# A change to a kernel

A Trainium2 kernel in raw Bass. Each change is traced through the code before it is run; then its result is given, and at the end why.

## The inputs

From the reference program:

~~~python
kernel_name = 'mk_adj_preln_d4_adj_256_8db07b'
~~~

The reference program's inputs, by name, type and shape:

~~~text
x: float32 [128, 64, 256]
adj: float32 [64, 64]
L0_gnn_Wg0: float32 [256, 256]
L0_gnn_bg0: float32 [256]
L0_gnn_Wg1: float32 [256, 256]
L0_gnn_bg1: float32 [256]
L0_gnn_Wih: float32 [4, 1024, 256]
L0_gnn_Whh: float32 [4, 1024, 256]
L0_gnn_bih: float32 [4, 1024]
L0_gnn_bhh: float32 [4, 1024]
L1_gnn_W_lin: float32 [256, 256]
L1_gnn_W_val: float32 [256, 256]
L1_gnn_a: float32 [4, 64]
L1_gnn_W_out: float32 [256, 256]
L1_gnn_src: int32 [512]
L1_gnn_dst: int32 [512]
L2_gnn_W1: float32 [512, 256]
L2_gnn_b1: float32 [512]
L2_gnn_g1: float32 [512]
L2_gnn_be1: float32 [512]
L2_gnn_W2: float32 [256, 512]
L2_gnn_b2: float32 [256]
L2_gnn_g2: float32 [256]
L2_gnn_be2: float32 [256]
L3_gnn_W: float32 [256, 256]
L3_gnn_a: float32 [512, 1]
~~~

## The kernel

This version passes the check below. Parts that the changes do not touch are left out, as marked.

~~~python
from contextlib import ExitStack
import concourse.bass as bass
from concourse import mybir
F32 = mybir.dt.float32
F32R = mybir.dt.float32r
I32 = mybir.dt.int32
ALU = mybir.AluOpType
ACT = mybir.ActivationFunctionType
AX = mybir.AxisListType
P = 128
BATCH, NODES, D = 128, 64, 256
ROWS = BATCH * NODES
# ... lines 13 to 15 left out
GROWS = GT * P
NG = ROWS // GROWS
# ... lines 18 to 20 left out
SKIPS = 4
SPILLS = 4
HID2 = 512
KH = HID2 // P
EPS = 1e-5
# ... lines 26 to 33 left out
def wait(eng, sem, value):
    if isinstance(value, int) and value <= 0:
        return
    eng.wait_ge(sem, value)
def f32(ap):
    return ap.bitcast(F32)
# ... lines 40 to 49 left out
    def sb(name, shape, dt=F32):
        at = -(-nc.sbuf_base // 32) * 32
        gap = -at % LINE // 4
        if gap:
            ctx.enter_context(nc.sbuf_tensor(name + "_gap", [P, gap], F32))
        return ctx.enter_context(nc.sbuf_tensor(name, shape, dt))
# ... lines 56 to 77 left out
class Late:
    ROWS_AT, CONSTS_AT, RANK_AT = 212864, 212352, 208256
    OPEN_AT, OPEN_END = 162304, 179712
    def __init__(self, core, a):
        nc = core.nc
        self.a = a
        sb = Placed(nc, self.ROWS_AT)
        self.x = [sb(f"l_x{b}", [P, GT, D]) for b in range(2)]
        self.w = [sb(f"l_w{b}", [P, KD, GROWS]) for b in range(2)]
        sb = Placed(nc, self.CONSTS_AT)
# ... lines 88 to 93 left out
        sb = Placed(nc, self.RANK_AT)
        self.own, self.other = sb("l_own", [P, GROWS]), sb("l_other", [P, GROWS])
        sb = Placed(nc, self.ROWS_AT)
# ... lines 97 to 103 left out
        sb = Placed(nc, self.OPEN_AT)
        self.w1_hi, self.w1_lo = sb("l_w1_hi", [P, KD, HID2], F32R), sb("l_w1_lo", [P, KD, HID2], F32R)
        self.xn, self.h, self.hat2 = sb("l_xn", [P, GT, D]), sb("l_h", [P, GT, D]), sb("l_hat2", [P, P])
        self.st, self.mv = sb("l_st", [P, GT, 6]), sb("l_mv", [P, GT, 2])
        self.ve, self.rs = sb("l_ve", [P, GT]), sb("l_rs", [P, GT])
        assert sb.at == self.OPEN_END
        self.opened = {n: core.sem("d_" + n) for n in "stats var_eps rstd_ready normed h_done hat_ready w1_hi_ready w1_ready".split()}
# ... lines 111 to 114 left out
        self.var_eps, self.rstd = core.sem("l_var_eps"), core.sem("l_rstd")
# ... lines 116 to 119 left out
        sb = Placed(core.nc, at)
# ... lines 121 to 129 left out
        self.late = late
        sb = Placed(core.nc, place["both"])
# ... lines 132 to 136 left out
        sb = Placed(core.nc, at + self.BYTES, 32)
# ... lines 138 to 148 left out
        sb = Placed(core.nc, at + self.BYTES + 4 * NODES * NODES, 32)
# ... lines 150 to 174 left out
    def __init__(self, eng, sem, n=0):
        self.eng, self.sem, self.n = eng, sem, n
# ... lines 177 to 180 left out
def gcn_phase(core, x, w, bg, adj_t, HT, wih, lstm_first):
    nc = core.nc
    NB = 4
    NI = NG // NB
    STAGES = 4
    with ExitStack() as ctx:
        sb, ps = allocator(nc, ctx)
# ... lines 188 to 197 left out
        mhalf = sb("a_mhalf", [P, GT])
        xt = [sb(f"a_xt{b}", [P, GT, D])[:, :, :] for b in range(NB)]
        st = [sb(f"a_st{b}", [P, GT, 6]) for b in range(NB)]
        mv = [sb(f"a_mv{b}", [P, GT, 2]) for b in range(NB)]
        ve = [sb(f"a_ve{b}", [P, GT]) for b in range(NB)]
        rstd = [sb(f"a_rstd{b}", [P, GT]) for b in range(NB)]
# ... lines 204 to 210 left out
        raw, first_hi, first_lo, first_rows = lstm_first
# ... lines 212 to 215 left out
        var_eps, rstd_ready, normed = core.sem("a_var_eps"), core.sem("a_rstd"), core.sem("a_normed")
        mm_done, hi_done, lo_done = core.sem("a_mm"), core.sem("a_hi"), core.sem("a_lo")
# ... lines 218 to 229 left out
        with nc.Block() as block:
            @block.sync
            def _(sp):
# ... lines 233 to 243 left out
                def body(it):
                    for b in range(NB):
                        sp.wait_ge(hi_done, half(it, 0, b))
# ... lines 247 to 249 left out
            def _(pool):
                nc.gpsimd.memset(adj_raw[:, :], 0.0).then_inc(zeroed, 1)
                nc.gpsimd.memset(mhalf[:, :], -0.5).then_inc(zeroed, 1)
# ... lines 253 to 256 left out
                def body(it):
                    for b in range(NB):
                        pool.wait_ge(var_eps, n(it, b))
                        wait(pool, normed, n(it, b) - NB)
                        nc.gpsimd.tensor_tensor(rstd[b][:, :], ve[b][:, :], mhalf[:, :], ALU.pow).then_inc(rstd_ready, 1)
                peeled(pool, NI, body)
            @block.vector
            def _(dve):
# ... lines 265 to 271 left out
                def moment(it, b):
# ... lines 273 to 279 left out
                    V.tensor_tensor(ve[b][:, :], ve[b][:, :], mv[b][:, :, 1], ALU.add).then_inc(var_eps, 1)
# ... lines 281 to 286 left out
                def lo_halves(it, s, b):
                    dve.wait_ge(hi_done, half(it, s, b))
                    if s == 1:
                        V.tensor_tensor(hT_lo[b][:, :, :], pV[b], f32(hT_hi[b][:, :, :]), ALU.subtract).then_inc(lo_done, 1)
                    else:
                        V.scalar_tensor_tensor(out=hT_lo[b][:, :, :], in0=pV[b], scalar=0.0, in1=f32(hT_hi[b][:, :, :]),
                                               op0=ALU.max, op1=ALU.subtract).then_inc(lo_done, 1)
                def row_sums():
# ... lines 295 to 298 left out
                    V.tensor_tensor(sums[lo_rows, :], pS[lo_rows], f32(sums[lo_rows, :]), ALU.subtract).then_inc(w_ready, 1)
                def weights():
# ... lines 301 to 308 left out
                    V.tensor_tensor(b_first[HI1, :], b_raw[HI1, 0, :], f32(b_first[HI1, :]), ALU.subtract).then_inc(w_ready, 1)
                    V.tensor_tensor(b_second[LO0, :], b_raw[HI0, 1, :], f32(b_second[HI0, :]), ALU.subtract).then_inc(w_ready, 1)
# ... lines 311 to 346 left out
            def _(act):
                def hi_of_rows(it, b):
                    act.wait_ge(normed, n(it, b))
                    wait(act, mm_done, mm(it - 1, 0, b))
                    nc.scalar.activation(xr[b][:, :, :], xt[b], ACT.Relu).then_inc(hi_done, 1)
                def body(it):
                    more = not (isinstance(it, int) and it == NI - 1)
                    for s in range(1, STAGES):
                        for b in range(NB):
                            act.wait_ge(mm_done, mm(it, s - 1, b))
                            if s == 1:
                                nc.scalar.activation(hT_hi[b][:, :, :], pV[b], ACT.Copy).then_inc(hi_done, 1)
                            elif s == 2:
                                nc.scalar.activation(hT_hi[b][:, :, :], pV[b], ACT.Relu).then_inc(hi_done, 1)
                            else:
                                nc.scalar.activation(u[b][:, :, :], pU[b], ACT.Copy).then_inc(hi_done, 1)
# ... lines 363 to 365 left out
                    for b in range(NB):
                        act.wait_ge(mm_done, mm(it, STAGES - 1, b))
                        nc.scalar.activation(HTg[:, :, NB * it + b, :], pV[b], ACT.Relu).then_inc(out_done, 1)
# ... lines 369 to 372 left out
            def _(pe):
# ... lines 374 to 378 left out
                def halves_ready(it, s, b):
                    pe.wait_ge(hi_done, half(it, s, b))
                    pe.wait_ge(lo_done, low(it, s, b))
                def neighbours(it, s, b, rows):
                    pe.wait_ge(hi_done, half(it, s, b))
# ... lines 384 to 420 left out
        sb = Placed(core.nc, Late.ROWS_AT)
# ... lines 422 to 427 left out
def lstm_phase(core, wih, whh, bih, bhh, HT, first, spill, spilled, x, tables, late):
    nc = core.nc
    NC4 = 4 * D
    I, F, G, O = range(4)
    SIG = {I: ACT.Sigmoid, F: ACT.Sigmoid, G: ACT.Tanh, O: ACT.Sigmoid}
    with ExitStack() as ctx:
        sb, ps = allocator(nc, ctx)
# ... lines 435 to 438 left out
        bias = sb("b_bias", [P, SKIPS, 8])
# ... lines 440 to 503 left out
        with nc.Block() as block:
            @block.sync
            def _(sp):
                sp.dma_start(bias[:, :, :], bih).then_inc(bias_in, 16)
# ... lines 508 to 563 left out
            def _(act):
                act.wait_ge(bias_ready, 1)
                for plan in plans:
                    def body(it, plan=plan):
                        for t in range(plan.p):
                            for b in range(2):
                                for s in range(2):
                                    wait(act, h_ready, plan.unit(it, t, b, s) - 1)
                                    for i, g in enumerate(plan.order(t)):
                                        act.wait_ge(gate_mm, plan.gate(it, t, b, s) + i + 1)
                                        nc.scalar.activation(gate[s][:, g, 0:plan.n], pG[s][:, g, 0:plan.n], SIG[g],
                                                             bias=bias[:, plan.p - 1, 2 * g + s:2 * g + s + 1])\
# ... lines 576 to 584 left out
            def _(pool):
                for plan in plans[1:]:
                    def body(it, plan=plan):
                        for t in range(1, plan.p):
                            for b in range(2):
                                for s in range(2):
                                    pool.wait_ge(gate_act, plan.gate(it, t, b, s) + 2)
                                    nc.gpsimd.tensor_tensor(gate[s][:, I, 0:plan.n], gate[s][:, I, 0:plan.n],
                                                            gate[s][:, G, 0:plan.n], ALU.mult).then_inc(ig_ready, 1)
# ... lines 594 to 600 left out
                    nc.gpsimd.tensor_tensor(tables.dcol[:, :], tables.deg[:, :], tables.mh[:, :], ALU.pow).then_inc(tables.root_ready, 1)
                    body(1)
            @block.vector
            def _(dve):
# ... lines 605 to 649 left out
                def degrees():
# ... lines 651 to 656 left out
                    V.tensor_reduce(tables.deg[:, :], tables.an[:, :], AX.X, ALU.add).then_inc(tables.deg_ready, 1)
# ... lines 658 to 711 left out
                nc.vector.tensor_tensor(bias[:, :, :], bias[:, :, :], bias2[:, :, :], ALU.add).then_inc(bias_ready, 1)
                for plan in plans:
                    n, T = plan.n, plan.p
                    after = plans[plan.p] if plan.p < SKIPS else None
                    def body(it, end=False, plan=plan, after=after, n=n, T=T):
                        for t in range(T):
                            for b in range(2):
                                for s in range(2):
# ... lines 720 to 732 left out
                                    if t == 0:
                                        dve.wait_ge(gate_act, g0 + 2)
                                        nc.vector.tensor_tensor(c, gate[s][:, I, 0:n], gate[s][:, G, 0:n],
                                                                ALU.mult).then_inc(cell_ready, 1)
                                    else:
                                        dve.wait_ge(gate_act, g0 + 3)
                                        nc.vector.tensor_tensor(c, gate[s][:, F, 0:n], c, ALU.mult).then_inc(fc_ready, 1)
                                        dve.wait_ge(fc_ready, plan.later(it, t, b, s) + 1)
                                        dve.wait_ge(ig_ready, plan.later(it, t, b, s) + 1)
                                        nc.vector.tensor_tensor(c, c, gate[s][:, I, 0:n], ALU.add).then_inc(cell_ready, 1)
                                    dve.wait_ge(gate_act, g0 + ng)
                                    dve.wait_ge(tanh_ready, un + 1)
                                    if t == T - 1:
                                        nc.vector.tensor_tensor(plan.windows(it, b, s, t), plan.flat(gate[s][:, O, :]),
                                                                plan.flat(tc[s][:, :]), ALU.mult).then_inc(h_ready, 1)
                                    else:
                                        nc.vector.tensor_tensor(tc[s][:, 0:n], gate[s][:, O, 0:n], tc[s][:, 0:n],
                                                                ALU.mult).then_inc(h_ready, 1)
# ... lines 751 to 778 left out
def edge_attention(core, x, x2, tables, h_rows, spilled, pairs, late):
# ... lines 780 to 787 left out
    with ExitStack() as ctx:
        sb, ps = allocator(nc, ctx)
        tab = tables.tab
        by_dst = sb("c_by_dst", [P, NODES, NODES])
        mhalf, unused = sb("c_mhalf", [P, GT]), sb("c_unused", [P, 1])
        xt, hst, landed = late.x, late.w, late.landed
        st, mv, ve, rstd = sb("c_st", [P, GT, 6]), sb("c_mv", [P, GT, 2]), sb("c_ve", [P, GT]), sb("c_rstd", [P, GT])
# ... lines 795 to 825 left out
        sem = {n: core.sem("c_" + n) for n in names}
# ... lines 827 to 841 left out
        with nc.Block() as block:
            @block.sync
            def _(sp):
# ... lines 845 to 854 left out
                def fetch(q, h):
                    G, b = NJ * q + h // KD, h % NR
                    wait(sp, x1_moved[b], 32 * ((NH // NR) * q + h // NR))
                    sp.wait_ge(x1_out[G % 2 if isinstance(G, int) else (h // KD) % 2], 16 * (NJ // 2 * q + h // KD // 2 + 1))
                    sp.dma_start(x1[b][:, :, :], halves_of(G, h)).then_inc(x1_moved[b], 16)
                def body(q, last=False):
# ... lines 861 to 869 left out
                    if last:
                        sp.wait_ge(sem["t2"], NG)
                        for b in range(2):
                            sp.wait_ge(x1_out[b], 16 * NG // 2)
# ... lines 874 to 899 left out
            def _(pool):
                nc.gpsimd.memset(mhalf[:, :], -0.5).then_inc(sem["half_set"], 1)
                nc.gpsimd.memset(lin[:, :], 0.0).then_inc(sem["half_set"], 1)
                pool.wait_ge(sem["half_set"], 2)
                def normalise(q, m):
                    G = NJ * q + m
                    pool.wait_ge(sem["var_eps"], G + 1)
                    nc.gpsimd.tensor_tensor(rstd[:, :], ve[:, :], mhalf[:, :], ALU.pow).then_inc(sem["rstd_ready"], 1)
# ... lines 908 to 910 left out
                    nc.gpsimd.tensor_tensor(xn[:, NT:, :], xt[m % 2][:, NT:, :],
                                            mv[:, NT:, 0:1].to_broadcast(shape), ALU.subtract).then_inc(sem["rstd_ready"], 1)
                    pool.wait_ge(sem["rstd_ready"], 2 * G + 2)
                    nc.gpsimd.tensor_tensor(xn[:, NT:, :], xn[:, NT:, :], rstd[:, NT:].unsqueeze(2).to_broadcast(shape),
                                            ALU.mult).then_inc(sem["normed"], 1)
                def make_pairs(first, end):
                    for n in range(first, end):
                        c, half = n // 2, slice(n % 2 * NODES // 2, (n % 2 + 1) * NODES // 2)
                        shape = [P, NODES // 2, NODES]
                        nc.gpsimd.tensor_tensor(pairs[:, c, :].rearrange("p (i j) -> p i j", j=NODES)[:, half, :],
                                                tab["src"][:, c, half].unsqueeze(2).to_broadcast(shape),
                                                tab["dst"][:, c, :].unsqueeze(1).to_broadcast(shape),
                                                ALU.mult).then_inc(sem["pairs_made"], 1)
# ... lines 924 to 939 left out
                pool.wait_ge(late.opened["var_eps"], 1)
                nc.gpsimd.tensor_tensor(late.rs[:, :], late.ve[:, :], mhalf[:, :], ALU.pow).then_inc(late.opened["rstd_ready"], 1)
# ... lines 942 to 1161 left out
            def _(act):
                def hi_halves(q, m):
                    act.wait_ge(sem["t2"], NJ * q + m + 1)
                    nc.scalar.activation(hT_hi[m % 2][:, :, :], pT[:, :, :], ACT.Relu).then_inc(sem["h_hi"], 1)
# ... lines 1166 to 1174 left out
                def relu(q, m, i):
                    for k in range(KD):
                        act.wait_ge(sem["z_mm"], KD * (QG * q + GG * m + i) + k + 1)
                        nc.scalar.activation(relu_rows[i % RB][:, k, :], pZ[i % 2][:, k, :], ACT.Relu).then_inc(sem["r_done"], 1)
# ... lines 1179 to 1238 left out
                nc.scalar.activation(late.h[:, :, :], late.xn[:, :, :], ACT.Relu).then_inc(late.opened["h_done"], 1)
            @block.vector
            def _(dve):
                V = nc.vector
                def add_x(q, m):
                    G = NJ * q + m
                    dve.wait_ge(sem["t1"], G + 1)
                    V.tensor_tensor(xt[m % 2][:, :, :], pTr, xt[m % 2][:, :, :], ALU.add).then_inc(sem["x1_done"], 1)
# ... lines 1247 to 1254 left out
                def moments(q, m):
# ... lines 1256 to 1263 left out
                    V.tensor_tensor(ve[:, :], ve[:, :], mv[:, :, 1], ALU.add).then_inc(sem["var_eps"], 1)
# ... lines 1265 to 1272 left out
                def lo_halves(q, m):
                    dve.wait_ge(sem["h_hi"], NJ * q + m + 1)
                    V.scalar_tensor_tensor(out=hT_lo[m % 2][:, :, :], in0=pT[:, :, :], scalar=0.0,
                                           in1=f32(hT_hi[m % 2][:, :, :]), op0=ALU.max, op1=ALU.subtract).then_inc(sem["h_lo"], 1)
# ... lines 1277 to 1314 left out
                def lo_of_attention(q):
                    dve.wait_ge(sem["at_hi"], q + 1)
                    V.tensor_tensor(weights[1][:, :, :].rearrange("p c s -> p (c s)"), pT[:, 0, :],
                                    f32(weights[0][:, :, :].rearrange("p c s -> p (c s)")), ALU.subtract).then_inc(sem["at_lo"], 1)
                def share(q, n):
# ... lines 1320 to 1322 left out
                    V.tensor_reduce(total[:, nodes], rows, AX.X, ALU.add).then_inc(sem["soft"], 1)
# ... lines 1324 to 1328 left out
                    V.tensor_tensor(full[:, n * EDGES:(n + 1) * EDGES].rearrange("p (i j) -> p i j", j=NODES), rows,
                                    inv[:, nodes].unsqueeze(2).to_broadcast([P, IF, NODES]), ALU.mult).then_inc(sem["full_done"], 1)
# ... lines 1331 to 1359 left out
                def body(q, last=False):
# ... lines 1361 to 1368 left out
                    def lo_of_sums(h):
                        dve.wait_ge(sem["y_hi"], NH * q + h + 1)
                        V.tensor_tensor(by_graph(yT_lo[h % 2]), pYT[h % 2].rearrange("p g (a c) -> p g a c", c=NODES),
                                        by_graph(f32(yT_hi[h % 2])), ALU.subtract).then_inc(sem["y_lo"], 1)
                    def add_out(h):
# ... lines 1374 to 1376 left out
                        V.tensor_tensor(part, pO[h % 2], part, ALU.add).then_inc(sem["x2_done"], 1)
# ... lines 1378 to 1413 left out
                def first_hat():
                    dve.wait_ge(opened["stats"], 2)
                    V.tensor_tensor(late.ve[:, :], late.ve[:, :], late.mv[:, :, 1], ALU.add).then_inc(opened["var_eps"], 1)
# ... lines 1417 to 1419 left out
                def first_rows(at, end):
                    dve.wait_ge(opened["rstd_ready"], 1)
                    for t in range(at, end):
                        last = V.tensor_scalar(late.xn[:, t, :], late.x[0][:, t, :], late.mv[:, t, 0:1], late.rs[:, t:t + 1],
                                               ALU.subtract, ALU.mult)
# ... lines 1425 to 1429 left out
                def low_weights(k):
                    dve.wait_ge(opened["w1_hi_ready"], k + 1)
                    V.tensor_tensor(late.w1_lo[:, k, :], late.w[0][:, k, :], f32(late.w1_hi[:, k, :]), ALU.subtract)\
# ... lines 1433 to 1438 left out
                def edge_rows():
                    V.tensor_tensor(tab["both"][:, :], oh_s, oh_d, ALU.add)
                    dve.wait_ge(tables.products, CHOSEN)
                    V.tensor_tensor(picked, pZ[0][0:NODES, 0, :], oh_d[0:NODES, :], ALU.mult).then_inc(tables.made, 1)
                    V.scalar_tensor_tensor(out=late.hat[:, :], in0=tables.an_t2[:, :], scalar=tables.dcol[:, 0:1],
                                           in1=pE[:, 0:NODES], op0=ALU.mult, op1=ALU.mult).then_inc(tables.made, 1)
                def edge_cuts():
# ... lines 1446 to 1448 left out
                    link(V.tensor_scalar(tab["cut"][:, :], tab["cut"][:, :], 1.0, BIG, ALU.subtract, ALU.mult))
                def edge_weight():
                    dve.wait_ge(tables.products, WEIGHED)
                    V.tensor_scalar(weight, pZ[0][:, 1, :], LOG_EPS, None, ALU.add).then_inc(tables.made, 1)
# ... lines 1453 to 1485 left out
        sb, _ = allocator(core.nc, ctx)
        sb("t_tables", [P, Tables.BYTES // 4])
        edge_attention(core, x, x2, tables, h_rows, spilled, pairs, late)
def conv_first(core, x2, H1, st1, mv1, W2, mhalf, late):
    nc = core.nc
    NI = NG // 2
    with ExitStack() as ctx:
        sb, ps = allocator(nc, ctx)
# ... lines 1494 to 1498 left out
        w1_hi, w1_lo, hat, st, mv, ve, rstd = late.w1_hi, late.w1_lo, late.hat2, late.st, late.mv, late.ve, late.rs
# ... lines 1500 to 1503 left out
        pW = ps("d_pW", [P, KH, GROWS])
        names = "half_set step agg_mm g_hi_done g_lo_done w1_mm h1_done".split()
        sem = {n: core.sem("d_" + n) for n in names}
        sem.update(late.opened)
        H1g = H1.rearrange("p k (g c) -> p k g c", c=GROWS)
        with nc.Block() as block:
# ... lines 1510 to 1519 left out
            def _(pool):
                nc.gpsimd.memset(mhalf[:, :], -0.5).then_inc(sem["half_set"], 1)
                pool.wait_ge(sem["half_set"], 1)
                def root(g):
                    pool.wait_ge(sem["var_eps"], g + 1)
                    nc.gpsimd.tensor_tensor(rstd[:, :], ve[:, :], mhalf[:, :], ALU.pow).then_inc(sem["rstd_ready"], 1)
                with pool.Fori(1, NG) as g:
                    root(g)
            @block.tensor
            def _(pe):
                pe.wait_ge(sem["hat_ready"], 1 + TILE_GRAPHS)
                def body(it):
                    for b in range(2):
                        g = 2 * it + b
                        aggregate(g, b)
                        if isinstance(g, int) and g == 1:
                            pe.wait_ge(sem["w1_ready"], KD)
                        if not (isinstance(g, int) and g == 0):
# ... lines 1538 to 1546 left out
                def first(g, b):
                    pe.wait_ge(sem["g_hi_done"], g + 1)
                    pe.wait_ge(sem["g_lo_done"], g + 1)
                    for m in range(KH):
                        wait(pe, sem["h1_done"], KH * (g - 1) + m + 1)
# ... lines 1552 to 1557 left out
                first(NG - 1, 1)
            @block.scalar
            def _(act):
                act.wait_ge(late.cols_in, 16 * len(late.cols))
                def keep(g, first, end):
                    for m in range(first, end):
                        act.wait_ge(sem["w1_mm"], KH * g + m + 1)
                        nc.scalar.activation(H1g[:, m, g, :], pW[:, m, :], ACT.Identity, bias=b1[:, m:m + 1])\
                            .then_inc(sem["h1_done"], 1)
                def relu(g, b):
                    act.wait_ge(sem["normed"], g + 1)
                    wait(act, sem["agg_mm"], g - 1)
                    nc.scalar.activation(h[b][:, :, :], xn[b][:, :, :], ACT.Relu).then_inc(sem["h_done"], 1)
                def body(it):
                    for b in range(2):
# ... lines 1573 to 1575 left out
                        if not (isinstance(g, int) and g == 0):
                            keep(g - 1, 0, KH // 2)
                        if not (isinstance(g, int) and g == NG - 1):
                            relu(g + 1, 1 - b)
                        if not (isinstance(g, int) and g == 0):
                            keep(g - 1, KH // 2, KH)
                both_ends(act, NI, body)
                keep(NG - 1, 0, KH)
            @block.vector
            def _(dve):
                V = nc.vector
                link = Chain(dve, sem["step"])
                def moments(g, b):
# ... lines 1589 to 1594 left out
                    V.memset(ve[:, :], EPS)
                    for t in range(GT):
                        last = V.bn_aggr(mv[:, t, :], st[:, t, :])
                    last.then_inc(sem["stats"], 1)
                    dve.wait_ge(sem["stats"], 2 * g + 2)
                    V.tensor_tensor(ve[:, :], ve[:, :], mv[:, :, 1], ALU.add).then_inc(sem["var_eps"], 1)
                def normalise(g, b):
                    dve.wait_ge(sem["rstd_ready"], g + 1)
                    if not (isinstance(g, int) and g < 2):
                        dve.wait_ge(sem["h_done"], g - 1)
                    for t in range(GT):
                        last = V.tensor_scalar(xn[b][:, t, :], xt[b][:, t, :], mv[:, t, 0:1], rstd[:, t:t + 1],
                                               ALU.subtract, ALU.mult)
                    last.then_inc(sem["normed"], 1)
                def measure(g, m):
                    dve.wait_ge(sem["h1_done"], KH * g + m + 1)
                    return V.bn_stats(st1[:, m, g, :], H1g[:, m, g, :])
                link = Chain(dve, sem["step"])
                def split_w2():
                    hi, lo = W2
                    link(V.tensor_copy(hi[:, :, :], w2))
                    link(V.tensor_tensor(lo[:, :, :], w2, f32(hi[:, :, :]), ALU.subtract))
                moments(1, 1)
                def body(it):
                    for b in range(2):
                        g = 2 * it + b
                        if not (isinstance(g, int) and g == NG - 1):
                            normalise(g + 1, 1 - b)
                        if not (isinstance(g, int) and g < 2):
                            for m in range(KH):
                                measure(g - 2, m)
                        dve.wait_ge(sem["g_hi_done"], g + 1)
                        V.tensor_tensor(g_lo[b][:, :, :], pA[b][:, :, :], f32(g_hi[b][:, :, :]), ALU.subtract)\
                            .then_inc(sem["g_lo_done"], 1)
                        if not (isinstance(g, int) and g >= NG - 2):
                            moments(g + 2, b)
                        if isinstance(g, int) and g == NG - 2:
                            split_w2()
                both_ends(dve, NI, body)
                for m in range(KH):
                    measure(NG - 2, m)
# ... lines 1636 to 1641 stand in the diff
def conv_second(core, a, x2, H1, mv, st2, mv2, W2, mhalf, late):
    nc = core.nc
    NI = NG // 2
    with ExitStack() as ctx:
# ... lines 1646 to 1652 stand in the diff
        r_lo = [sb(f"f_rlo{b}", [P, KH, GROWS], F32R) for b in range(2)]
        pO = [ps(f"f_pO{b}", [P, KD, GROWS]) for b in range(2)]
        names = "consts cleared folds halves first_relu first_lo step affine_ready relu_done hi_done lo_done o_mm o_done last_mm last_o".split()
        sem = {n: core.sem("f_" + n) for n in names}
        H1g = H1.rearrange("p k (g c) -> p k g c", c=GROWS)
        loads = [(late.w_raw[:, :, :], a["w3"]), (late.a_row[:, :, :], a["a3"].rearrange("p (h d) -> p h d", h=2)),
                 (late.ident[:, :], a["ident"])]
        for g in range(TILE_GRAPHS):
            loads.append((late.adj2[g * NODES:(g + 1) * NODES, :], a["adj"]))
        _, again, _ = row_buffers(H1)
        CLEARED = 7
        with nc.Block() as block:
            @block.sync
# ... lines 1666 to 1678 stand in the diff
                nc.gpsimd.memset(late.own[S2:S2 + 1, :], 1.0).then_inc(sem["cleared"], 1)
                nc.gpsimd.memset(late.other[S1:S1 + 1, :], 1.0).then_inc(sem["cleared"], 1)
                pool.wait_ge(sem["cleared"], CLEARED)
                pool.wait_ge(sem["consts"], 16 * len(loads))
                for i in range(2):
                    wait(pool, sem["folds"], i)
                    nc.gpsimd.tensor_tensor(late.prod[:, :, :], late.w_raw[:, :, :],
                                            late.a_row[:, i, :].unsqueeze(1).to_broadcast([P, KD, D]), ALU.mult).then_inc(sem["cleared"], 1)
                pool.wait_ge(sem["halves"], 1)
                nc.gpsimd.tensor_tensor(late.w_lo[:, :, :], late.w_raw[:, :, :], f32(late.w_hi[:, :, :]), ALU.subtract)
            @block.vector
            def _(dve):
# ... lines 1691 to 1706 stand in the diff
                    dve.wait_ge(sem["o_done"], g + 1)
# ... lines 1708 to 1725 stand in the diff
                def last_weights():
                    pair = slice(S1, 2 * S2, S2)
                    dve.wait_ge(sem["cleared"], CLEARED)
                    dve.wait_ge(sem["folds"], 2)
                    link(V.tensor_copy(late.wa_hi[:, :, pair], late.wa[:, :, :]))
                    V.tensor_tensor(late.wa_lo[:, :, pair], late.wa[:, :, :], f32(late.wa_hi[:, :, pair]), ALU.subtract)
                    for h in range(TILE_GRAPHS):
                        rows = slice(h * NODES, (h + 1) * NODES)
                        V.tensor_scalar(late.mask[rows, :, rows], late.adj2[rows, :].unsqueeze(1).to_broadcast([NODES, GT, NODES]),
                                        0.0, MASK, ALU.is_equal, ALU.mult)
                split_first()
                def body(it):
                    for b in range(2):
                        g = 2 * it + b
                        if not (isinstance(g, int) and g == NG - 1):
                            split(g + 1, 1 - b)
                        if isinstance(g, int) and g == NG - 2:
                            fold(1)
                            last_weights()
                        if not (isinstance(g, int) and g == 0):
                            measure(g - 1)
                        if isinstance(g, int) and g == 1:
                            fold(0)
                both_ends(dve, NI, body)
                for m in range(KD):
                    if m < KD - 1:
                        dve.wait_ge(sem["last_o"], m + 1)
                    else:
                        dve.wait_ge(sem["o_done"], NG)
                    link(V.bn_stats(st2[:, m, NG - 1, :], H1g[:, m, NG - 1, :]))
                    link(V.bn_aggr(mv2[:, m, :], st2[:, m, :, :].rearrange("p g s -> p (g s)")))
# ... lines 1757 to 1769 stand in the diff
                    wait(act, sem["o_done"], g)
                    if not end:
                        act.wait_ge(sem["o_mm"], g + 1)
                    nc.scalar.activation(unused[:, :], scale[:, 0:1], ACT.Copy)
                    for m in range(KD):
                        if end and m < KD - 1:
                            act.wait_ge(sem["last_mm"], m + 1)
                        elif end:
                            act.wait_ge(sem["o_mm"], NG)
                        last = nc.scalar.activation(H1g[:, m, g, :], pO[b][:, m, :], ACT.Identity, bias=b2[:, m:m + 1])
# ... lines 1780 to 1786 stand in the diff
                        g = 2 * it + b
                        if not (isinstance(g, int) and g >= NG - 2):
                            relu(g + 2, b)
                        keep(g, b)
                        if isinstance(g, int) and g == 1:
                            act.wait_ge(sem["consts"], 16 * len(loads))
                            nc.scalar.activation(late.w_hi[:, :, :], late.w_raw[:, :, :], ACT.Copy).then_inc(sem["halves"], 1)
                            nc.scalar.activation(late.ident_r[:, :], late.ident[:, :], ACT.Copy)
                both_ends(act, NI, body)
            @block.tensor
            def _(pe):
                def body(it):
                    for b in range(2):
# ... lines 1800 to 1815 stand in the diff
                                last.then_inc(sem["last_mm"], 1)
                        last.then_inc(sem["o_mm"], 1)
                both_ends(pe, NI, body)
def dense_attention(core, x2, out, H1, mv2, mhalf, late):
    nc = core.nc
    NI = NG // NX
    with ExitStack() as ctx:
        sb, ps = allocator(nc, ctx)
        ident, ident_r, w_hi, w_lo, wa_hi, wa_lo, mask = (late.ident, late.ident_r, late.w_hi, late.w_lo, late.wa_hi, late.wa_lo,
                                                          late.mask)
        g2, be2, own, other = late.cols["g2"], late.cols["be2"], late.own, late.other
        ve2, rstd2 = sb("e_ve2", [P, KD]), sb("e_rstd2", [P, KD])
        scale, shift, moved = sb("e_scale", [P, KD]), sb("e_shift", [P, KD]), sb("e_moved", [P, KD])
# ... lines 1829 to 1831 left out
        st, mv, ve, rstd = sb("e_st", [P, GT, 6]), sb("e_mv", [P, GT, 2]), sb("e_ve", [P, GT]), sb("e_rstd", [P, GT])
# ... lines 1833 to 1844 left out
        def rows_bank(g):
            return pO[:, :, :] if isinstance(g, int) and 0 < g < FIRST else pTr
        def tail_bank(t):
            return (pTr if t < KD else pW)[:, KD * (t % KD), :]
        names = ("step y_done t1 x3_done stats var_eps "
                 "rstd_ready off_ready normed t2 h_hi h_lo w_mm rank_mm own_done other_done s_mm e_done v_done soft exp_done t3 "
                 "p_done o_mm out_done tail_mm tail_done").split()
        sem = {n: core.sem("e_" + n) for n in names}
        landed = late.again_in
        stored = [core.sem(f"e_stored{b}") for b in range(2)]
        H1g = H1.rearrange("p k (g c) -> p k g c", c=GROWS)
        blocks = [slice(h * NODES, (h + 1) * NODES) for h in range(TILE_GRAPHS)]
        SOFT = 5
        def exists(g):
            return not isinstance(g, int) or 0 <= g < NG
# ... lines 1860 to 1864 left out
        with nc.Block() as block:
            @block.sync
            def _(sp):
# ... lines 1868 to 1875 left out
                sp.wait_ge(sem["out_done"], NG - 1)
                sp.dma_start(out[NG - 2], res[NG % 2]).then_inc(stored[NG % 2], 16)
                for i in range(2):
                    tiles = slice(i * GT // 2, (i + 1) * GT // 2)
                    sp.wait_ge(sem["tail_done"], i + 1)
                    sp.dma_start(out[NG - 1][:, tiles, :], res[(NG - 1) % 2][:, tiles, :]).then_inc(stored[(NG - 1) % 2], 16)
                sp.wait_ge(stored[NG % 2], 16 * NG // 2)
                sp.wait_ge(stored[(NG - 1) % 2], 16 * NG // 2 + 16)
            @block.gpsimd
            def _(pool):
                pool.wait_ge(late.var_eps, 2)
                nc.gpsimd.tensor_tensor(rstd2[:, :], ve2[:, :], mhalf[:, 0:KD], ALU.pow).then_inc(late.rstd, 1)
                def root(g):
                    pool.wait_ge(sem["var_eps"], g + 1)
                    wait(pool, sem["normed"], g)
                    nc.gpsimd.tensor_tensor(rstd[:, :], ve[:, :], mhalf[:, :], ALU.pow).then_inc(sem["rstd_ready"], 1)
                peeled(pool, NG, root)
            @block.tensor
            def _(pe):
                def rows(g):
                    if isinstance(g, int) and g < FIRST:
# ... lines 1897 to 1905 left out
                def turn(g):
                    pe.wait_ge(sem["normed"], g + 1)
                    if isinstance(g, int) and g < FIRST - 1:
                        pe.wait_ge(sem["x3_done"], 1)
                    else:
                        pe.wait_ge(sem["x3_done"], g + 2 if exists(g + 1) else NG)
# ... lines 1912 to 1971 left out
                def attend_last():
                    pe.wait_ge(sem["v_done"], NG)
                    pe.wait_ge(sem["p_done"], NG)
                    pe.wait_ge(sem["h_lo"], NG)
                    for t in range(GT):
                        nc.tensor.matmul(tail_bank(t), probT[:, t, :], v[(NG - 1) % 2][:, t, :], start=True, stop=True)\
# ... lines 1978 to 1981 left out
            def _(act):
                def second_norm(g):
                    wait(act, sem["t1"], g)
                    for k in range(KD):
                        nc.scalar.activation(y[:, k, :], H1g[:, k, g, :], ACT.Identity, bias=shift[:, k:k + 1],
                                             scale=scale[:, k:k + 1]).then_inc(sem["y_done"], 1)
                def normalise(g, b):
                    act.wait_ge(sem["off_ready"], g + 1)
                    wait(act, sem["t2"], g)
                    for t in range(GT):
                        last = nc.scalar.activation(xn[:, t, :], x3[b % NX][:, t, :], ACT.Identity, bias=off[:, t:t + 1],
                                                    scale=rstd[:, t:t + 1])
                    last.then_inc(sem["normed"], 1)
                def relu(g, b):
                    act.wait_ge(sem["t2"], g + 1)
                    wait(act, sem["w_mm"], g - 1)
                    nc.scalar.activation(hT_hi[b % 2][:, :, :], pT[:, :, :], ACT.Relu).then_inc(sem["h_hi"], 1)
# ... lines 1999 to 2002 left out
                relu(0, 0)
                normalise(1, 1)
                def step(g, b):
# ... lines 2006 to 2015 left out
                    if exists(g + 1):
                        relu(g + 1, b + 1)
# ... lines 2018 to 2030 left out
            def _(dve):
                V = nc.vector
                link = Chain(dve, sem["step"])
                V.tensor_scalar(ve2[:, :], mv2[:, :, 1], EPS, None, ALU.add).then_inc(late.var_eps, 1)
                dve.wait_ge(late.rstd, 2)
# ... lines 2036 to 2038 left out
                def add_x(g, b):
# ... lines 2040 to 2042 left out
                    V.tensor_tensor(x3[b % NX], rows_bank(g), xt[b % 2], ALU.add).then_inc(sem["x3_done"], 1)
                def measure(g, b):
# ... lines 2045 to 2055 left out
                    V.tensor_tensor(ve[:, :], ve[:, :], mv[:, :, 1], ALU.add).then_inc(sem["var_eps"], 1)
                def offset(g):
                    dve.wait_ge(sem["rstd_ready"], g + 1)
                    wait(dve, sem["normed"], g)
                    V.scalar_tensor_tensor(out=off[:, :], in0=mv[:, :, 0], scalar=-1.0, in1=rstd[:, :], op0=ALU.mult,
                                           op1=ALU.mult).then_inc(sem["off_ready"], 1)
                def lo_halves(g, b):
                    dve.wait_ge(sem["h_hi"], g + 1)
                    V.scalar_tensor_tensor(out=hT_lo[b % 2][:, :, :], in0=pT[:, :, :], scalar=0.0, in1=f32(hT_hi[b % 2][:, :, :]),
                                           op0=ALU.max, op1=ALU.subtract).then_inc(sem["h_lo"], 1)
# ... lines 2066 to 2084 left out
                    def link(ins):
                        n[0] += 1
                        ins.then_inc(sem["soft"], 1)
                        dve.wait_ge(sem["soft"], SOFT * g + n[0])
# ... lines 2089 to 2106 left out
                def add_last():
                    b = NG - 1
                    dve.wait_ge(stored[b % 2], 16 * (NG // 2 - 1))
# ... lines 2110 to 2117 left out
def later_layers(core, a, x2, out, late):
    with ExitStack() as ctx:
        sb, _ = allocator(core.nc, ctx)
        H1 = sb("H1", [P, KH, ROWS])[:, :, :]
        small = sb("half", [P, GT + 2 * KH + 2 * KD])
        mhalf, mv1 = small[:, 0:GT], small[:, GT:GT + 2 * KH].rearrange("p (m s) -> p m s", s=2)
# ... lines 2124 to 2133 left out
        core = Core(nc, ctx)
# ... lines 2135 to 2196 left out
~~~

## The check

Each version is built for the chip and then run in the instruction-level simulator with its race detector on. The run must end, and the outputs must be finite and agree with the reference within bounds. A version can fail by a data race, a semaphore race, a deadlock, NaN or inf, wrong values, a read of memory that it has not written, or a refusal by the build. The simulator fills memory that was never written with NaN and refuses most reads of bytes that still belong to an earlier tile.

## Change 1, to the kernel above

~~~diff
--- before.py
+++ after.py
@@ -1636,6 +1636,7 @@
                 for m in range(KH):
                     link(measure(NG - 1, m))
                     link(V.bn_aggr(mv1[:, m, :], st1[:, m, :, :].rearrange("p g s -> p (g s)")))
+                V.tensor_scalar(late.ve[:, :], mv1[:, :, 1], EPS, None, ALU.add).then_inc(late.var_eps, 1)
 def row_buffers(H1):
     free = H1[:, KD:, :].rearrange("p k (g t d) -> p (k g) t d", t=GT, d=D)
     return ([free[:, at + b] for b in range(n)] for at, n in ((0, NX), (NX, 2), (NX + 2, 2)))
@@ -1646,7 +1647,7 @@
         sb, ps = allocator(nc, ctx)
         unused = sb("f_unused", [P, 1])
         g1, be1, b2 = (late.cols[n] for n in ("g1", "be1", "b2"))
-        ve, rstd = sb("f_ve", [P, KH]), sb("f_rstd", [P, KH])
+        rstd = sb("f_rstd", [P, KH])
         scale, shift, moved = sb("f_scale", [P, KH]), sb("f_shift", [P, KH]), sb("f_moved", [P, KH])
         r = [sb(f"f_r{b}", [P, KH, GROWS]) for b in range(2)]
         r_hi = [sb(f"f_rhi{b}", [P, KH, GROWS], F32R) for b in range(2)]
@@ -1666,13 +1667,15 @@
             def _(sp):
                 for t, src in loads:
                     sp.dma_start(t, src).then_inc(sem["consts"], 16)
-                sp.wait_ge(sem["relu_done"], NG)
+                sp.wait_ge(sem["relu_done"], NG - 1)
+                sp.wait_ge(sem["first_lo"], KH)
                 for b in range(2):
                     sp.dma_start(again[b], x2[b]).then_inc(late.again_in[b], 16)
             @block.gpsimd
             def _(pool):
                 pool.wait_ge(late.var_eps, 1)
-                nc.gpsimd.tensor_tensor(rstd[:, :], ve[:, :], mhalf[:, :], ALU.pow).then_inc(late.rstd, 1)
+                nc.gpsimd.tensor_tensor(rstd[:, :], late.ve[:, :], mhalf[:, :], ALU.pow).then_inc(late.rstd, 1)
+                pool.wait_ge(sem["first_lo"], KH)
                 for t in (f32(late.wa_hi[:, :, :]), f32(late.wa_lo[:, :, :]), f32(late.mask[:, :, :]), late.own[:, :], late.other[:, :]):
                     nc.gpsimd.memset(t, 0.0).then_inc(sem["cleared"], 1)
                 pool.wait_ge(sem["cleared"], CLEARED - 2)
@@ -1691,16 +1694,15 @@
                 V = nc.vector
                 link = Chain(dve, sem["step"])
                 dve.wait_ge(late.cols_in, 16 * len(late.cols))
-                V.tensor_scalar(ve[:, :], mv[:, :, 1], EPS, None, ALU.add).then_inc(late.var_eps, 1)
                 dve.wait_ge(late.rstd, 1)
                 link(V.tensor_tensor(scale[:, :], g1[:, :], rstd[:, :], ALU.mult))
                 link(V.tensor_tensor(moved[:, :], mv[:, :, 0], scale[:, :], ALU.mult))
                 V.tensor_tensor(shift[:, :], be1[:, :], moved[:, :], ALU.subtract).then_inc(sem["affine_ready"], 1)
                 def split(g, b):
-                    dve.wait_ge(sem["relu_done"], g + 1)
+                    dve.wait_ge(sem["relu_done"], g)
                     wait(dve, sem["o_mm"], g - 1)
                     V.tensor_copy(r_hi[b][:, :, :], r[b][:, :, :]).then_inc(sem["hi_done"], 1)
-                    dve.wait_ge(sem["hi_done"], g + 1)
+                    dve.wait_ge(sem["hi_done"], g)
                     V.tensor_tensor(r_lo[b][:, :, :], r[b][:, :, :], f32(r_hi[b][:, :, :]), ALU.subtract)\
                         .then_inc(sem["lo_done"], 1)
                 def measure(g):
@@ -1708,18 +1710,12 @@
                     for m in range(KD):
                         V.bn_stats(st2[:, m, g, :], H1g[:, m, g, :])
                 def split_first():
+                    dve.wait_ge(sem["affine_ready"], 1)
                     for k in range(KH):
-                        if k < KH - 1:
-                            dve.wait_ge(sem["first_relu"], k + 1)
-                            link(V.tensor_copy(r_hi[0][:, k, :], r[0][:, k, :]))
-                            V.tensor_tensor(r_lo[0][:, k, :], r[0][:, k, :], f32(r_hi[0][:, k, :]), ALU.subtract)\
-                                .then_inc(sem["first_lo"], 1)
-                        else:
-                            dve.wait_ge(sem["relu_done"], 1)
-                            V.tensor_copy(r_hi[0][:, k, :], r[0][:, k, :]).then_inc(sem["hi_done"], 1)
-                            dve.wait_ge(sem["hi_done"], 1)
-                            V.tensor_tensor(r_lo[0][:, k, :], r[0][:, k, :], f32(r_hi[0][:, k, :]), ALU.subtract)\
-                                .then_inc(sem["lo_done"], 1)
+                        link(V.tensor_scalar(r[0][:, k, :], H1g[:, k, 0, :], scale[:, k:k + 1], shift[:, k:k + 1], ALU.mult, ALU.add))
+                        dve.wait_ge(sem["first_relu"], k + 1)
+                        V.scalar_tensor_tensor(out=r_lo[0][:, k, :], in0=r[0][:, k, :], scalar=0.0, in1=f32(r_hi[0][:, k, :]),
+                                               op0=ALU.max, op1=ALU.subtract).then_inc(sem["first_lo"], 1)
                 def fold(i):
                     dve.wait_ge(sem["cleared"], CLEARED + i + 1)
                     V.tensor_reduce(late.wa[:, :, i:i + 1], late.prod[:, :, :], AX.X, ALU.add).then_inc(sem["folds"], 1)
@@ -1757,13 +1753,17 @@
             @block.scalar
             def _(act):
                 act.wait_ge(sem["affine_ready"], 1)
+                def first_high():
+                    for m in range(KH):
+                        nc.scalar.activation(r_hi[0][:, m, :], H1g[:, m, 0, :], ACT.Relu, bias=shift[:, m:m + 1],
+                                             scale=scale[:, m:m + 1]).then_inc(sem["first_relu"], 1)
                 def relu(g, b):
-                    wait(act, sem["lo_done"], g - 1)
+                    act.wait_ge(sem["first_lo"], KH)
+                    if not (isinstance(g, int) and g < 3):
+                        act.wait_ge(sem["lo_done"], g - 2)
                     for m in range(KH):
                         last = nc.scalar.activation(r[b][:, m, :], H1g[:, m, g, :], ACT.Relu, bias=shift[:, m:m + 1],
                                                     scale=scale[:, m:m + 1])
-                        if isinstance(g, int) and g == 0 and m < KH - 1:
-                            last.then_inc(sem["first_relu"], 1)
                     last.then_inc(sem["relu_done"], 1)
                 def keep(g, b):
                     end = isinstance(g, int) and g == NG - 1
@@ -1780,7 +1780,7 @@
                         if end and m < KD - 1:
                             last.then_inc(sem["last_o"], 1)
                     last.then_inc(sem["o_done"], 1)
-                relu(0, 0)
+                first_high()
                 relu(1, 1)
                 def body(it):
                     for b in range(2):
@@ -1800,16 +1800,13 @@
                         g = 2 * it + b
                         first = isinstance(g, int) and g == 0
                         if not first:
-                            pe.wait_ge(sem["lo_done"], g + 1)
+                            pe.wait_ge(sem["lo_done"], g)
                         wait(pe, sem["o_done"], g - 1)
                         for m in range(KD):
                             c = slice(m * P, (m + 1) * P)
                             for k in range(KH):
                                 if first and m == 0:
-                                    if k < KH - 1:
-                                        pe.wait_ge(sem["first_lo"], k + 1)
-                                    else:
-                                        pe.wait_ge(sem["lo_done"], 1)
+                                    pe.wait_ge(sem["first_lo"], k + 1)
                                 last = mm3(nc, pO[b][:, m, :], W2[0][:, k, c], W2[1][:, k, c], r_hi[b][:, k, :],
                                            r_lo[b][:, k, :], k == 0, k == KH - 1)
                             if isinstance(g, int) and g == NG - 1 and m < KD - 1:
~~~

### Trace

1. The hunks in order.
   - conv_first tail: a `V.tensor_scalar` writes `late.ve` from `mv1[:, :, 1]` and increments `late.var_eps`.
   - conv_second allocation: `f_ve` goes, so later buffers shift down slightly.
   - SP: waits `relu_done` NG-1 and `first_lo` KH before loading `again`.
   - Pool: the root reads `late.ve`; a `first_lo` KH wait precedes the memsets.
   - DVE: the old var_eps write goes; `split` counts drop by one; `split_first` computes `r[0]` itself and forms `r_lo[0]`.
   - ACT: `first_high` writes `r_hi[0]` and increments `first_relu`; `relu` gets new waits; `relu(0, 0)` becomes `first_high()`.
   - PE: waits `lo_done` at g, and `first_lo` k+1 for g = 0.

2. Shapes. `HID2 = 512` gives KH = 4. `own` and `other` fill 208256 to 212352, 4096 bytes for two rows of GROWS floats, so GROWS = 512 and GT = 4. `late.ve` is [P, 4] and `mv1[:, :, 1]` is [P, 4] with step 2: legal fp32 SBUF operands. `late.ve`, `mhalf` and `rstd` are also all [P, 4] for the pow.

3. Is the tail write of `late.ve` ordered? conv_first names the same tensor `ve`. Its last Pool reader is `root(NG-1)`, and `normalise(NG-1)` waits `rstd_ready` at NG on DVE, well before the tail. The read of `mv1` follows `link(V.bn_aggr(mv1...))`. Chain's call body is left out, but the printed inner `link` increments and then waits, and the tail's measure-then-aggregate pair rests on the same. The Trainium skill's VectorE page says the DRAIN does not make a same-engine read-after-write safe, so that wait is what matters.

4. Do conv_second's buffers overwrite `late.ve` before Pool reads it? The Late open area is 162304 to 179712. Its parts are 16384 bytes for w1, xn and h, 512 for hat2, and four small tensors; they sum to 17408 only if each small one takes 128. So `late.ve` lies at about 179456. H1 takes 131072 bytes, and the r, r_hi and r_lo pairs take 49152, with W2 and the small tensors below or around them. The six buffers can therefore cover 179456. Exact bases are in left-out lines, so the worst case is taken: any of the six.
   The first writers are ACT `first_high` into `r_hi[0]` behind `act.wait_ge(sem["affine_ready"], 1)`, DVE into `r[0]` behind `dve.wait_ge(sem["affine_ready"], 1)`, and later `r[1]`, `r_hi[1]`, `r_lo`. `affine_ready` comes after `dve.wait_ge(late.rstd, 1)`, which the Pool pow increments on completion. The read of `late.ve` thus precedes every such write. SP's loads go to Late constants, and DMA order there is unchanged. The overlap is harmless.

5. `late.var_eps`: conv_first brings it to 1, and the old increment is removed. dense_attention brings it to 2, and its Pool waits 2. No wait has two possible suppliers.

6. `split_first`, k = 0. `scale` was written under `link`, `shift` increments `affine_ready`, and both are complete. The `tensor_scalar` into `r[0][:, 0, :]` is linked, so the next instruction's read of it is ordered. DVE waits `first_relu` 1, which ACT raises when `r_hi[0][:, 0, :]` is written, then forms max(r, 0) - r_hi into `r_lo[0]` and raises `first_lo` to 1. At k = 3, `first_relu` 4 gives `first_lo` 4. All four increments are kept, whereas formerly only three were used. Concurrent DVE and ACT accesses to H1g are both reads.
   Arithmetic: hi is the rounded Relu of a fused affine, and lo is the difference from DVE's two-rounding value. They differ at fp32 rounding level, and lo absorbs the difference, so the sum stays accurate. A negative `r[0]` is clipped by max 0. The outputs stay F32R, as elsewhere.

7. Removed waits: DVE's `relu_done` 1 and `hi_done` 1 for g = 0. The first is replaced by DVE's own linked write, the second by `first_relu`.

8. ACT counts. `relu(1)` raises `relu_done` to 1, and `relu(g)` raises it to g. `split(g)` waits g, then raises `hi_done` to g, waits g, and raises `lo_done` to g. For g = 1, `o_mm` 0 is skipped.
   `r[g % 2]` is overwritten by `relu(g)`, whose earlier reader is `split(g-2)`. For g = 2 that is `split_first`, closed by `first_lo` 4; for g = 3, `lo_done` 1; for g = 10, `lo_done` 8; for NG-1, `lo_done` NG-3. Inside a symbolic loop `relu(g + 2)` has g + 2 of at least 4, so skipping below 3 never applies there wrongly.

9. `r_hi[0]` and `r_lo[0]` are rewritten by `split(2)` after `o_mm` 1, meaning after PE's group 0. In general `split(g)` waits `o_mm` g-1, covering group g-2.

10. PE. Group 0 at m = 0 waits `first_lo` 1 to 4. That also covers `r_hi`, since DVE waited `first_relu` before the increment. Group 1 waits `lo_done` 1, and NG-1 waits NG-1, which is the final value of `lo_done`. No wait exceeds its supply.

11. Deadlock by hand. Pool pow, then DVE affine, then ACT `first_high` with no further wait, then DVE four cuts, `first_lo` 4. That frees Pool, ACT `relu(1)` and PE group 0. `split(1)` needs `relu_done` 1. At g = 1, `split(2)` needs `relu_done` 2, from `relu(2)` before `keep(0)`, and `o_mm` 1. `fold(0)` needs `cleared` 8: Pool is past `first_lo` and needs only the consts. ACT `relu(3)` needs `lo_done` 1, already supplied. At the end SP needs NG-1 from NG-1 relus: exact.

12. SP: does loading `again` overwrite H1 still being read? `again` is cut from `H1[:, KD:, :]`. The group-0 readers are ACT `first_high` and DVE `tensor_scalar`, both finished before `first_lo` 4. The remaining readers finish by `relu_done` NG-1, since ScalarE's queue is a strict FIFO by the skill's PSUM page and each last activation carries the increment. Results are written only to m < KD.

13. Weighing. No count is short and no write lacks an order. The riskiest new access is Pool's read of `late.ve` in an area conv_second's buffers may cover; `dve.wait_ge(late.rstd, 1)` before `affine_ready` closes it. What remains uncertain is Chain's unseen body and the unprinted placements. The forecast is that the version will pass.

Verdict before the run: it passes the check (chance of passing: 88 in 100).

### Result

The version passed the check.

## Why change 1 passed

A near version failed with a data race:

~~~text
RaceCondition: Single-core race (core 0)
READ(f_shift) without proper synchronization with prior op WRITE(f_shift) which is DVE instruction #2194, but this READ is only synchronized with DVE instructions through #2193.
Prior Instruction I-13423 : DVE TensorTensor wait:S[f_step]>=2 out=[dt.float32@f_shift_set:[[4, 128], [1, 4]]] in=[dt.float32@l_cols_55_set+8:[[18, 128], [1, 4]], dt.float32@f_moved_set:[[4, 128], [1, 4]]] op=AluOpType.subtract  update:S[f_affine_ready]++1
[cut]
~~~

From that version to this one:

~~~diff
--- before.py
+++ after.py
@@ -1711,4 +1711,5 @@
                         V.bn_stats(st2[:, m, g, :], H1g[:, m, g, :])
                 def split_first():
+                    dve.wait_ge(sem["affine_ready"], 1)
                     for k in range(KH):
                         link(V.tensor_scalar(r[0][:, k, :], H1g[:, k, 0, :], scale[:, k:k + 1], shift[:, k:k + 1], ALU.mult, ALU.add))
~~~

The change makes DVE read `shift` itself. Before, `shift` was read on ACT, behind `act.wait_ge(sem["affine_ready"], 1)`. Now `split_first` reads `shift[:, k:k + 1]` as a scalar operand on the very engine that has just written it with `V.tensor_tensor(shift[:, :], be1[:, :], moved[:, :], ALU.subtract).then_inc(sem["affine_ready"], 1)`. That write is not under `link`, so without an added wait nothing on DVE waits for it, unlike `scale` and `moved`.

The line that closes this is `dve.wait_ge(sem["affine_ready"], 1)` at the head of `split_first`. The near version lacks only that line. Its run reports a READ of `f_shift` against the prior DVE TensorTensor subtract that updates `f_affine_ready`, with the read synchronized "only" through the DVE instruction before it. The reader is likely the first `tensor_scalar`; the message as printed cuts it off.

The rule comes from the message and from the Trainium skill's VectorE page: DVE program order and the DRAIN do not make a same-engine read-after-write safe, and a `[P,1]` scalar operand was measured stale on trn2 without a semaphore or an intervening op.

The other counts hold: `relu_done`, `hi_done` and `lo_done` each lose one increment, and their waits drop with them.

The trace in hindsight. The forecast was right. Step 6 touched the deciding place: "`shift` increments `affine_ready`, and both are complete". The claim is true, but the step does not quote the added DVE wait that makes it so; the nearest is step 4, which cites that line for the first write of `r[0]`. Step 13 ranks the read of `late.ve` as riskiest, while the near run shows that DVE's read of `shift` is a new access that races without its wait.

Step 6 is loose, though not false, in "formerly only three were used": formerly only three increments went to `first_lo`, and the fourth cut incremented `lo_done`.

The pass settles, for the simulator only, the doubts over Chain and the placements. Steps 3 and 4 rested on left-out lines: Chain's body and the buffer bases.

To carry over. When work moves onto the engine that wrote its operands, check that each operand's last write is waited for on that same engine, since the wait that protected it may have stood only on the engine that used to read it.
